# A change to a kernel

A Trainium2 kernel in raw Bass. Each change is traced through the code before it is run; then its result is given, and at the end why.

## The inputs

The reference program's inputs, by name, type and shape:

~~~text
x: float32 [4, 512, 256]
ctx_1024: float32 [4, 1024, 256]
itok_BxS_0_511: int32 [4, 512]
mask_SxS2_fk1: float32 [512, 1024]
L0_attn_Wq: float32 [256, 256]
L0_attn_Wk: float32 [256, 256]
L0_attn_Wv: float32 [256, 256]
L0_attn_Wo: float32 [256, 256]
L0_attn_bo: float32 [256]
L0_xattn_Wq: float32 [256, 256]
L0_xattn_Wkv: float32 [512, 256]
L0_xattn_Wo: float32 [256, 256]
L0_ffn_k0: bool [512, 1024]
L0_ffn_k1: bool [1024, 1024]
L0_ffn_k2: bool [1024, 256]
L0_ffn_s0: float32 []
L0_ffn_s1: float32 []
L0_ffn_s2: float32 []
L1_attn_Wq: float32 [1024, 256]
L1_attn_Wk: float32 [1024, 256]
L1_attn_Wv: float32 [1024, 256]
L1_attn_Wo: float32 [256, 1024]
L1_attn_q_gamma: float32 [64]
L1_attn_q_beta: float32 [64]
L1_attn_k_gamma: float32 [64]
L1_attn_k_beta: float32 [64]
L1_xattn_Wq: float32 [256, 256]
L1_xattn_bq: float32 [256]
L1_xattn_Wk: float32 [256, 256]
L1_xattn_bk: float32 [256]
L1_xattn_Wv: float32 [256, 256]
L1_xattn_bv: float32 [256]
L1_xattn_Wo: float32 [256, 256]
L1_xattn_bo: float32 [256]
L1_ffn_Wr: float32 [256, 8]
L1_ffn_br: float32 [8]
L1_ffn_W1: float32 [8, 256, 512]
L1_ffn_b1: float32 [8, 512]
L1_ffn_W2: float32 [8, 512, 256]
L1_ffn_b2: float32 [8, 256]
~~~

## The kernel

This version passes the check below. Parts that the changes do not touch are left out, as marked.

~~~python
from contextlib import ExitStack
import numpy as np
import concourse.bass as bass
from concourse import mybir
F32 = mybir.dt.float32
F32R = mybir.dt.float32r
I32 = mybir.dt.int32
U8 = mybir.dt.uint8
ALU = mybir.AluOpType
ACT = mybir.ActivationFunctionType
AX = mybir.AxisListType
P = 128
B, S, D = 4, 512, 256
SC = 1024
T, KD, CT = S // P, D // P, SC // P
H, HD = 16, D // 16
PADW = 32
WIN = 128
NOFF = 4
LH = 64
LD = H * LH
LM = LD // P
F = 1024
FM = F // P
E, ED = 8, 512
EM = ED // P
# ... lines 27 to 30 left out
class Stage:
# ... lines 32 to 35 left out
    def sem(self, name):
        s = self.ctx.enter_context(self.nc.semaphore(f"{self.name}_{name}"))
        self.sems.append(s)
        return s
    def sb(self, name, shape, dt=F32):
        return self.ctx.enter_context(self.nc.sbuf_tensor(f"{self.name}_{name}", shape, dt))
# ... lines 42 to 47 left out
class Chain:
    def __init__(self, eng, sem):
        self.eng, self.sem, self.n = eng, sem, 0
    def __call__(self, ins):
        self.n += 1
        ins.then_inc(self.sem, 1)
        self.eng.wait_ge(self.sem, self.n)
class Buffers:
    pass
def decoder(nc, a, out, n_batches=B, last_stage=99):
    top = ExitStack()
    def sb(name, shape, dt=F32):
        return top.enter_context(nc.sbuf_tensor(name, shape, dt))
    L = Buffers()
    L.kv_table = nc.dram_tensor("kv_table", [SC, 2 * D], F32).ap()
    L.scaled_mask = nc.dram_tensor("scaled_mask", [S, SC], F32).ap()
    L.PS = top.enter_context(nc.psum_tensor("PS", [P, 8 * 512], F32))
    L.ident = sb("ident", [P, P])
    L.ones = sb("ones", [1, P])
    L.eps = sb("eps", [P, 1])
    L.zero = sb("zero", [P, 1])
    L.sel = {n: sb(f"sel_{n}", [P, 4 * P], F32R) for n in ("q_hi", "q_lo", "k_hi", "k_lo")}
    L.window = sb("window", [P, 2 * P])
    L.causal = sb("causal", [P, P])
    L.a0q = sb("a0q", [P, KD, D])
    L.a0k = sb("a0k", [P, KD, D])
    L.a0v = sb("a0v", [P, KD, D])
    L.a0o = sb("a0o", [P, KD, D])
    L.a0bo = sb("a0bo", [1, D])
    L.x0q = sb("x0q", [P, KD, D])
    L.x0kv = sb("x0kv", [P, KD, 2 * D])
    L.x0o = sb("x0o", [P, KD, D])
    L.k0_words, L.k1_words, L.k2_words = (sb(n, [P, r, c // 4], I32) for n, r, c in (("k0", 2 * KD, F), ("k1", FM, F), ("k2", FM, D)))
    L.k0, L.k1, L.k2 = (w[:, :, :].bitcast(U8) for w in (L.k0_words, L.k1_words, L.k2_words))
    L.scales = sb("scales", [P, 4])
    L.a1q = sb("a1q", [P, KD, LD])
    L.a1k = sb("a1k", [P, KD, LD])
    L.a1v = sb("a1v", [P, KD, LD])
    L.a1o = sb("a1o", [P, LM, D])
    L.gains = sb("gains", [P, 4])
    L.k_gains = sb("k_gains", [P, 2, LH])
    L.x1q = sb("x1q", [P, KD, D])
    L.x1k = sb("x1k", [P, KD, D])
# ... lines 91 to 97 stand in the diff
    L.b1 = sb("b1", [P, E * EM])
    L.b2 = sb("b2", [E, D])
    L.x_tok = sb("x_tok", [P, T, D])
    L.x_T = sb("x_T", [P, KD, S])
    L.ctx_T = sb("ctx_T", [P, KD, SC])
    L.mixed = sb("mixed", [P, T, D])
    scale_mask(nc, a, L)
    setup(nc, a, L)
    with nc.Fori(0, n_batches) as b:
        load_batch(nc, a, b, L)
        with Stage(nc, "gat") as gs:
            context_table(nc, a, b, gs, L)
            window_attention(nc, gs, L)
            if last_stage >= 1:
# ... lines 112 to 119 stand in the diff
            linear_attention(nc, L)
        if last_stage >= 6:
# ... lines 122 to 129 stand in the diff
        mask = st.sb("mask", [P, T, SC])
        loaded, scaled, written = st.sem("loaded"), st.sem("scaled"), st.sem("written")
        with nc.Block("scale_mask") as block:
            @block.sync
            def _(sp):
                sp.dma_start(mask[:, :, :], a["mask_SxS2_fk1"].rearrange("(t p) n -> p t n", p=P)).then_inc(loaded, 16)
                sp.wait_ge(scaled, 1)
                sp.dma_start(L.scaled_mask.rearrange("(t p) n -> p t n", p=P), mask[:, :, :]).then_inc(written, 16)
                sp.wait_ge(written, 16)
            @block.vector
            def _(dve):
                dve.wait_ge(loaded, 16)
                nc.vector.tensor_scalar(mask[:, :, :], mask[:, :, :], NEG, None, ALU.mult).then_inc(scaled, 1)
def setup(nc, a, L):
    with Stage(nc, "set") as st:
        loads = [0]
        loaded, memset, piece, sel_done = st.sem("loaded"), st.sem("memset"), st.sem("const"), st.sem("sel_done")
        turned, copied_v, copied_s = st.sem("turned"), st.sem("copied_v"), st.sem("copied_s")
        vec = st.sem("vec")
# ... lines 149 to 170 left out
        direct += [
            (L.a0q[:, :, :], a["L0_attn_Wq"].rearrange("(k p) n -> p k n", p=P)),
            (L.a0k[:, :, :], a["L0_attn_Wk"].rearrange("(k p) n -> p k n", p=P)),
            (L.a0v[:, :, :], a["L0_attn_Wv"].rearrange("(k p) n -> p k n", p=P)),
            (L.a0o[:, :, :], a["L0_attn_Wo"].rearrange("(k p) n -> p k n", p=P)),
            (L.a0bo[:, :], a["L0_attn_bo"].rearrange("(a n) -> a n", a=1)),
# ... lines 177 to 183 stand in the diff
            (b1_rows[:, :], a["L1_ffn_b1"].rearrange("e (m p) -> (e m) p", p=P)),
            (L.b2[:, :], a["L1_ffn_b2"]),
        ]
        for i in range(3):
            direct.append((L.scales[:, i:i + 1], a[f"L0_ffn_s{i}"].rearrange("(a n) -> a n", a=1).to_broadcast((P, 1))))
        for i, n in enumerate(("q_gamma", "q_beta", "k_gamma", "k_beta")):
# ... lines 190 to 196 left out
        with small, nc.Block("setup") as block:
# ... lines 198 to 246 left out
            def _(dve):
# ... lines 248 to 270 left out
                for w in (L.a1q, L.a1k):
                    heads = w[:, :, :].rearrange("p k (h d) -> p (k h) d", d=LH)
# ... lines 273 to 275 left out
def bank_of(L, i, n=512):
    return L.PS[:, i * 512:i * 512 + n]
def load_batch(nc, a, b, L):
    with Stage(nc, "load") as st:
        ctx = st.sb("ctx", [P, CT, D])
        x_in, ctx_in, turned, cv, cs = (st.sem(n) for n in ("x_in", "ctx_in", "turned", "copied_v", "copied_s"))
        jobs = [([L.x_tok[:, t, k * P:(k + 1) * P] for k in range(KD)], L.x_T[:, :, t * P:(t + 1) * P]) for t in range(T)]
        jobs += [([ctx[:, t, k * P:(k + 1) * P] for k in range(KD)], L.ctx_T[:, :, t * P:(t + 1) * P]) for t in range(CT)]
        with nc.Block("load_batch") as block:
# ... lines 285 to 306 left out
            def _(dve):
                for n, (_, to) in enumerate(jobs):
                    if n % 2 == 0:
                        dve.wait_ge(turned, n + 1)
                        nc.vector.tensor_copy(to, bank_of(L, n % 4, 2 * P).rearrange("p (k n) -> p k n", k=2)).then_inc(cv, 1)
def store_batch(nc, b, out, x_tok):
    with Stage(nc, "store") as st:
        stored = st.sem("stored")
        with nc.Block("store_batch") as block:
            @block.sync
            def _(sp):
                sp.dma_start(out[bass.ds(b, 1), :, :].rearrange("a (t p) d -> p (a t) d", p=P), x_tok[:, :, :]).then_inc(stored, 16)
                sp.wait_ge(stored, 16)
def context_table(nc, a, b, gs, L):
    gs.selected = gs.sb("selected", [P, T, NOFF, 2 * D])
    gs.rows = gs.sb("rows", [P, NOFF, T], I32)
# ... lines 323 to 335 stand in the diff
                with nc.allow_non_contiguous_dma("token numbers, 2 KB"):
# ... lines 337 to 344 stand in the diff
                    if n >= 4:
                        pe.wait_ge(cs if n % 2 else cv, (n - 4) // 2 + 1)
                    for k in range(KD):
                        last = nc.tensor.matmul(bank_of(L, n % 4), L.ctx_T[:, k, n * P:(n + 1) * P], L.x0kv[:, k, :],
                                                start=(k == 0), stop=(k == KD - 1))
                    last.then_inc(made, 1)
            @block.scalar
            def _(act):
                for n in range(1, CT, 2):
                    act.wait_ge(made, n + 1)
                    nc.scalar.copy(kv[:, n, :], bank_of(L, n % 4)).then_inc(cs, 1)
            @block.vector
            def _(dve):
                step = Chain(dve, vec)
                for n in range(0, CT, 2):
                    dve.wait_ge(made, n + 1)
                    nc.vector.tensor_copy(kv[:, n, :], bank_of(L, n % 4)).then_inc(cv, 1)
                dve.wait_ge(tok_in, 16)
# ... lines 363 to 366 left out
                step(nc.vector.tensor_scalar(gs.lowest[:, :, :], shifted[:, :, :], 0.0, LOWEST, ALU.is_lt, ALU.mult))
                nc.vector.tensor_scalar(gs.rows[:, :, :].rearrange("p o t -> p t o"), shifted[:, :, :], 0.0, float(SC - 1),
                                        ALU.max, ALU.min).then_inc(gs.rows_done, 1)
def project_heads(nc, st, L, name, q, k, v, sync=None):
    plain = [(w, "qk"[w], m, c) for w in range(2) for m in range(KD) for c in range((q, k)[w][1].shape[2] // 512)]
    stack = [(w, "qk"[w], m, c) for w in range(2) for m in range(H // 2) for c in range((q, k)[w][1].shape[2] // 512)]
    NP, NS, NV = len(plain), len(stack), v[1].shape[2] // P
# ... lines 374 to 381 stand in the diff
            if sync is not None:
                block.sync(sync)
            @block.tensor
            def _(pe):
                for n, (w, _, m, c) in enumerate(plain):
                    if n >= 2:
                        pe.wait_ge(hi_done, n - 1)
                        pe.wait_ge(lo_done, n - 1)
                    weights, x = (q, k)[w][0:2]
                    for kt in range(KD):
                        last = nc.tensor.matmul(bank_of(L, n % 2), weights[:, kt, m * P:(m + 1) * P], x[:, kt, cols(c)], start=(kt == 0), stop=(kt == KD - 1))
# ... lines 393 to 404 stand in the diff
                for n, (w, what, m, c) in enumerate(stack):
                    if n >= 4:
                        pe.wait_ge(s_s if n % 2 else s_v, (n - 4) // 2 + 1)
# ... lines 408 to 410 left out
                    nc.tensor.matmul(o, L.sel[what + "_lo"][:, at], parts[w][1][:, m // 4, cols(c)], start=False, stop=True).then_inc(s_made, 1)
            @block.scalar
            def _(act):
# ... lines 414 to 422 stand in the diff
                        nc.scalar.copy((q, k)[w][3][:, m, cols(c)], bank_of(L, 2 + n % 4)).then_inc(s_s, 1)
            @block.vector
            def _(dve):
                for n, (w, _, m, c) in enumerate(plain):
# ... lines 427 to 435 stand in the diff
                        nc.vector.tensor_copy((q, k)[w][3][:, m, cols(c)], bank_of(L, 2 + n % 4)).then_inc(s_v, 1)
# ... lines 437 to 448 stand in the diff
        return keys(t)[1] * P
    def column(i):
# ... lines 451 to 454 left out
    def copy_turned(copy, eng, n, done):
        u, half = n // 2, n % 2
        nb = len(blocks(units[u][0])[half])
        eng.wait_ge(turned, n + 1)
        if u >= slots:
            eng.wait_ge(summed, (u - slots) // UG + 1)
        copy(pT[:, u % slots, half * nb:(half + 1) * nb, :], bank_of(L, 4 + half, nb * P).rearrange("p (c n) -> p c n", n=P)).then_inc(done, 1)
# ... lines 462 to 467 left out
    with nc.Block(name) as block:
# ... lines 469 to 475 left out
        def _(pe):
# ... lines 477 to 497 left out
            def mix(g, part):
                last_u = (g + 1) * UG - 1
                if part == 0:
                    pe.wait_ge(pT_v, last_u + 1)
                    pe.wait_ge(pT_s, last_u + 1)
                    pe.wait_ge(cleared, 2)
                    if g >= 2:
                        pe.wait_ge(normed, g - 1)
                t = units[last_u][0]
                first, nk = keys(t)
                for c in range(part * nk // PARTS, (part + 1) * nk // PARTS):
                    for j in range(4):
                        h = 4 * (g % (H // 4)) + j
                        slot = (g * UG + j // per_unit) % slots
                        last = nc.tensor.matmul(bank_of(L, 6 + g % 2)[j * PADW:j * PADW + HD, 0:P], v[:, first + c, h * HD:(h + 1) * HD],
                                                pT[:, slot, (j % per_unit) * nk + c, :], start=(c == 0), stop=(c == nk - 1))
                if part == PARTS - 1:
                    last.then_inc(summed, 1)
# ... lines 516 to 546 left out
        def _(dve):
# ... lines 548 to 558 left out
            for n in range(END):
                for g in groups_with_last(n - 4 - PARTS):
                    normalise(g)
                if n < NU:
# ... lines 563 to 568 left out
                    for i, h in enumerate(hs):
                        at = 2 * (n % 2) * 512 + column(i)
                        nc.vector.tensor_tensor_reduce(out=sc[n % 4][:, column(i):column(i) + width(t)], in0=L.PS[:, at:at + width(t)], in1=mask(t),
                                                       scale=1.0, scalar=LOWEST, op0=ALU.add, op1=ALU.max, accum_out=mx[:, t, h:h + 1]).then_inc(masked, 1)
                    if pool is not None:
                        negate(nc.vector, n)
                if 2 <= n < NU + 2:
                    copy_turned(nc.vector.tensor_copy, dve, 2 * (n - 2), pT_v)
def window_attention(nc, gs, L):
    with Stage(nc, "win") as st:
        qS, kS = st.sb("qS", [P, H // 2, S], F32R), st.sb("kS", [P, H // 2, S], F32R)
# ... lines 580 to 585 stand in the diff
                        out=gs.selected[:, t, o, :], out_offset=None, in_=L.kv_table,
                        in_offset=bass.IndirectOffsetOnAxis(ap=gs.rows[:, o, t:t + 1], axis=0)).then_inc(gs.gathered[t][o], 16)
        def keys(t):
# ... lines 589 to 591 left out
        project_heads(nc, st, L, "win_project", (L.a0q, L.x_T, no_bias, qS), (L.a0k, L.x_T, no_bias, kS), (L.a0v, L.x_T, None, v))
        sc = st.sb("sc", [P, 4, SC])
        attend(nc, st, L, "window", qS, kS, v, [sc[:, i, :] for i in range(4)], 4, keys, lambda t: L.window[:, 2 * P - P * keys(t)[1]:2 * P], 3, pool=gather)
def project_norm(nc, name, L, weight, bias):
    with Stage(nc, name) as st:
        mT = st.sb("mT", [P, T, KD, P])
        res = st.sb("res", [P, T, D])
        turned, mT_done, made = st.sem("turned"), st.sem("mT_done"), st.sem("made")
        tail = NormTail(nc, st, L, res, turned_banks=(6, 7))
        with nc.Block(name) as block:
            @block.tensor
            def _(pe):
                for t in range(T):
                    for k in range(KD):
                        last = nc.tensor.transpose(bank_of(L, t)[:, k * P:(k + 1) * P], L.mixed[:, t, k * P:(k + 1) * P], L.ident[:, :])
                    last.then_inc(turned, 1)
                for t in range(T):
                    pe.wait_ge(mT_done, t + 1)
                    o = bank_of(L, 4 + t % 2, D)
                    if t >= 2:
                        pe.wait_ge(tail.added, t - 1)
                    if bias is not None:
                        nc.tensor.matmul(o, L.ones[:, :], bias[:, :], start=True, stop=False)
                    for k in range(KD):
                        last = nc.tensor.matmul(o, mT[:, t, k, :], weight[:, k, :], start=(k == 0 and bias is None), stop=(k == KD - 1))
                    last.then_inc(made, 1)
                tail.turn(pe)
            @block.scalar
            def _(act):
                for t in range(T):
                    act.wait_ge(turned, t + 1)
                    nc.scalar.copy(mT[:, t, :, :], bank_of(L, t, KD * P).rearrange("p (k n) -> p k n", k=KD)).then_inc(mT_done, 1)
                tail.finish(act)
            @block.vector
            def _(dve):
                step = Chain(dve, tail.vec)
                for t in range(T):
                    dve.wait_ge(made, t + 1)
                    nc.vector.tensor_tensor(res[:, t, :], bank_of(L, 4 + t % 2, D), L.x_tok[:, t, :], ALU.add).then_inc(tail.added, 1)
                    dve.wait_ge(tail.added, t + 1)
                    tail.stats_of(step, t)
                    if t >= 1:
                        tail.norm(dve, t - 1)
                tail.norm(dve, T - 1)
class NormTail:
    def __init__(self, nc, st, L, res, turned_banks, turn_x=True):
        self.nc, self.L, self.res, self.banks = nc, L, res, turned_banks
        self.stats, self.mv = st.sb("stats", [P, T, 6]), st.sb("mv", [P, T, 2])
        self.std, self.rstd = st.sb("std", [P, T]), st.sb("rstd", [P, T])
        self.added, self.var_done, self.std_done, self.rstd_done, self.new_x, self.x_turned, self.xT_done, self.vec = (
            st.sem(n) for n in ("added", "var_done", "std_done", "rstd_done", "new_x", "x_turned", "xT_done", "vec"))
    def stats_of(self, step, t):
        step(self.nc.vector.bn_stats(self.stats[:, t, :], self.res[:, t, :]))
        self.nc.vector.bn_aggr(self.mv[:, t, :], self.stats[:, t, :]).then_inc(self.var_done, 1)
    def norm(self, dve, t):
        dve.wait_ge(self.std_done, t + 1)
        self.nc.vector.reciprocal(self.rstd[:, t:t + 1], self.std[:, t:t + 1]).then_inc(self.rstd_done, 1)
        dve.wait_ge(self.rstd_done, t + 1)
        self.nc.vector.tensor_scalar(self.L.x_tok[:, t, :], self.res[:, t, :], self.mv[:, t, 0:1], self.rstd[:, t:t + 1],
                                     ALU.subtract, ALU.mult).then_inc(self.new_x, 1)
    def turn_tile(self, pe, t, bank):
        pe.wait_ge(self.new_x, t + 1)
        for k in range(KD):
            last = self.nc.tensor.transpose(bank_of(self.L, bank)[:, k * P:(k + 1) * P],
                                            self.L.x_tok[:, t, k * P:(k + 1) * P], self.L.ident[:, :])
        last.then_inc(self.x_turned, 1)
    def root(self, act, t):
        act.wait_ge(self.var_done, t + 1)
        self.nc.scalar.activation(self.std[:, t:t + 1], self.mv[:, t, 1:2], ACT.Sqrt, bias=self.L.eps[:, :]).then_inc(self.std_done, 1)
    def copy_turned(self, act, t, bank):
        act.wait_ge(self.x_turned, t + 1)
        self.nc.scalar.copy(self.L.x_T[:, :, t * P:(t + 1) * P],
                            bank_of(self.L, bank, KD * P).rearrange("p (k n) -> p k n", k=KD)).then_inc(self.xT_done, 1)
# ... lines 665 to 669 left out
    def finish(self, act, turned=True):
        for t in range(T):
            self.root(act, t)
            if turned and t >= 1:
                self.copy_turned(act, t - 1, self.banks[(t - 1) % 2])
        if turned:
# ... lines 676 to 712 stand in the diff
                    for o in range(NOFF):
# ... lines 714 to 753 stand in the diff
        def pair(name, shape):
            return [st.sb(f"{name}_{w}", shape, F32R) for w in ("hi", "lo")]
        h1, h2 = pair("h1", [P, FM, S]), pair("h2", [P, FM, S])
        x2 = [h[:, 0:KD, :] for h in h2]
        w0 = st.sb("w0", [P, KD, F], F32R)
        w1 = st.sb("w1", [P, NR, FM, P], F32R)
        w2 = st.sb("w2", [P, FM, D], F32R)
        full = st.sb("full", [P, 4, S])
        w0_half = L.mixed[:, 0:2, :].rearrange("p m (k n) -> p m k n", k=KD)
        res = L.mixed
        names = ("w0_done", "w1_done", "w2_done", "x_hi", "x_lo", "made", "relued", "hi_done", "lo_done", "summed")
        w0_done, w1_done, w2_done, x_hi, x_lo, made, relued, hi_done, lo_done, summed = (st.sem(n) for n in names)
        tail = NormTail(nc, st, L, res, turned_banks=(6, 7))
# ... lines 767 to 846 left out
def linear_attention(nc, L):
    HM = LM // 2
    HW = LD // 2
    with Stage(nc, "lin") as st:
# ... lines 851 to 855 left out
        oT = st.sb("oT", [P, LM, P])
# ... lines 857 to 859 left out
        res = L.mixed
# ... lines 861 to 864 left out
        tail = NormTail(nc, st, L, res, turned_banks=None)
        def heads(ap):
            return ap.rearrange("p (h d) -> p h d", d=LH)
        with nc.Block("linear") as block:
            @block.tensor
            def _(pe):
# ... lines 871 to 910 left out
                def mix(t):
                    for half in range(2):
                        pe.wait_ge(v_done, 2 * t + half + 1)
                        pe.wait_ge(masked, 4 * t + 2 * half + 2)
                        if t >= 1:
                            pe.wait_ge(state_done, 4 * (t - 1) + 2 * half + 2)
                            pe.wait_ge(oT_done, 2 * (t - 1) + half + 1)
                        for i in range(HM):
                            m = half * HM + i
                            o = bank_of(L, 6 + half)[:, i * P:(i + 1) * P]
                            if t >= 1:
                                nc.tensor.matmul(o, state[:, m, :], qkT[:, 0, m, :], start=True, stop=False)
                            for j in range(2):
                                h = 2 * m + j
                                last = nc.tensor.matmul(o[j * LH:(j + 1) * LH, :], v[:, t % 2, h * LH:(h + 1) * LH], aT[:, half, j, i, :],
                                                        start=(t == 0), stop=True)
                        last.then_inc(mixed_in, 1)
# ... lines 928 to 935 left out
                def output(t):
                    pe.wait_ge(oT_done, 2 * t + 2)
                    pe.wait_ge(masked, 4 * t + 3)
                    for m in range(LM):
                        last = nc.tensor.matmul(bank_of(L, 4, D), oT[:, m, :], L.a1o[:, m, :], start=(m == 0), stop=(m == LM - 1))
                    last.then_inc(summed, 1)
# ... lines 942 to 964 left out
            def _(act):
# ... lines 966 to 971 left out
                def root(t, what):
                    for half in range(2):
                        n = 4 * t + 2 * what + half
                        act.wait_ge(sum_done, n + 1)
                        nc.scalar.activation(std[:, n, :], ssum[:, n, :], ACT.Sqrt, scale=1.0 / LH, bias=L.eps[:, :]).then_inc(rooted, 1)
                def norm(t, what):
                    for half in range(2):
                        square(t, what, half)
                    root(t, what)
# ... lines 981 to 1082 left out
def cross_attention(nc, a, L):
    with Stage(nc, "cross") as st:
        qS, kS = st.sb("qS", [P, H // 2, S], F32R), st.sb("kS", [P, H // 2, SC], F32R)
# ... lines 1086 to 1088 left out
        mask = st.sb("mask", [P, 2, SC])
        mask_in = [st.sem("mask_in0"), st.sem("mask_in1")]
        def load(sp, t):
            sp.dma_start(mask[:, t % 2, :], L.scaled_mask[t * P:(t + 1) * P, :]).then_inc(mask_in[t % 2], 16)
# ... lines 1093 to 1095 left out
        def load_rest(sp, masked):
            for t in range(2, T):
                sp.wait_ge(masked, H * (t - 1))
                load(sp, t)
        def mask_ready(dve, t, hs):
            if hs[0] == 0:
                dve.wait_ge(mask_in[t % 2], 16 * (t // 2 + 1))
        project_heads(nc, st, L, "cross_project", (L.x1q, L.x_T, bias_of(0), qS), (L.x1k, L.ctx_T, bias_of(1), kS),
# ... lines 1104 to 1112 stand in the diff
            return [st.sb(f"{name}_{w}", shape, F32R) for w in ("hi", "lo")]
        x2 = pair("x", [P, KD, S])
        w1, w2 = st.sb("w1", [P, 2, KD, ED]), st.sb("w2", [P, 2, EM, D])
        w1p, w2p = pair("w1", [P, 2, KD, ED]), pair("w2", [P, 2, EM, D])
        full = st.sb("full", [P, 4, S])
        hp = pair("h", [P, 2, EM, S])
        logit, prob, rest, top8, cw = (st.sb(n, [P, T, E]) for n in ("logit", "prob", "rest", "top8", "cw"))
        lmax, lden = st.sb("lmax", [P, T]), st.sb("lden", [P, T])
# ... lines 1121 to 1131 stand in the diff
                for e in range(E):
                    if e >= 2:
# ... lines 1134 to 1153 stand in the diff
                    o = bank_of(L, 4)[:, t * E:(t + 1) * E]
                    nc.tensor.matmul(o, L.ones[:, :], L.br[:, :], start=True, stop=False)
                    for k in range(KD):
                        last = nc.tensor.matmul(o, L.x_T[:, k, t * P:(t + 1) * P], L.wr[:, k, :], start=False, stop=(k == KD - 1))
                    last.then_inc(routed, 1)
                def up(e):
                    pe.wait_ge(w_lo, 2 * e + 1)
                    for m in range(EM):
# ... lines 1162 to 1168 left out
                        last.then_inc(made, 1)
# ... lines 1170 to 1187 left out
                for t in range(T):
                    pe.wait_ge(cwT_done, 1)
                    nc.tensor.matmul(bank_of(L, 6 + t % 2)[:, (t // 2) * D:(t // 2 + 1) * D], cwT[:, t, :], L.b2[:, :], start=True, stop=True).then_inc(biased, 1)
                pe.wait_ge(acc_done, T)
# ... lines 1192 to 1196 left out
            def _(act):
                def relu(n):
                    act.wait_ge(made, n + 1)
                    if n >= 4:
                        act.wait_ge(lo_done, n - 3)
                    nc.scalar.activation(full[:, n % 4, :], bank_of(L, n % 4), ACT.Relu, bias=L.b1[:, n:n + 1]).then_inc(relued, 1)
                    act.wait_ge(relued, n + 1)
                    e, m = n // EM, n % EM
# ... lines 1205 to 1221 stand in the diff
                for t in range(T):
                    nc.vector.tensor_scalar(logit[:, t, :], logit[:, t, :], lmax[:, t:t + 1], None, ALU.subtract).then_inc(shifted, 1)
                dve.wait_ge(exped, T)
                step(nc.vector.reciprocal(lden[:, :], lden[:, :]))
                for t in range(T):
                    step(nc.vector.tensor_scalar(prob[:, t, :], prob[:, t, :], lden[:, t:t + 1], None, ALU.mult))
# ... lines 1228 to 1230 left out
                    nc.vector.tensor_tensor(cw[:, t, :], prob[:, t, :], rest[:, t, :], ALU.subtract).then_inc(cw_done, 1)
                for t in range(T):
                    dve.wait_ge(biased, t + 1)
                for t in range(T):
                    nc.vector.tensor_tensor(acc[:, t, :], bank_of(L, 6 + t % 2)[:, (t // 2) * D:(t // 2 + 1) * D], L.x_tok[:, t, :], ALU.add).then_inc(acc_done, 1)
                def low(n):
                    dve.wait_ge(hi_done, n + 1)
                    e, m = n // EM, n % EM
                    nc.vector.tensor_tensor(hp[1][:, e % 2, m, :], full[:, n % 4, :], hp[0][:, e % 2, m, :].bitcast(F32), ALU.subtract).then_inc(lo_done, 1)
                def add(n):
# ... lines 1241 to 1285 left out
~~~

## The check

Each version is built for the chip and then run in the instruction-level simulator with its race detector on. The run must end, and the outputs must be finite and agree with the reference within bounds. A version can fail by a data race, a semaphore race, a deadlock, NaN or inf, wrong values, a read of memory that it has not written, or a refusal by the build. The simulator fills memory that was never written with NaN and refuses most reads of bytes that still belong to an earlier tile.

## Change 1, to the kernel above

~~~diff
--- before.py
+++ after.py
@@ -91,7 +91,7 @@
     L.x1v = sb("x1v", [P, KD, D])
     L.x1o = sb("x1o", [P, KD, D])
     L.x1bqk = sb("x1bqk", [P, 2, KD])
-    L.x1bv = sb("x1bv", [1, D])
+    L.x1bv = sb("x1bv", [P, D])
     L.x1bo = sb("x1bo", [1, D])
     L.wr = sb("wr", [P, KD, E])
     L.br = sb("br", [1, E])
@@ -112,8 +112,6 @@
                 project_norm(nc, "a0p", L, L.a0o, L.a0bo)
             if last_stage >= 3:
                 gather_attention(nc, gs, L)
-        if last_stage >= 3:
-            project_norm(nc, "x0p", L, L.x0o, None)
         if last_stage >= 4:
             sign_ffn(nc, L)
         if last_stage >= 5:
@@ -122,8 +120,9 @@
             cross_attention(nc, a, L)
             project_norm(nc, "x1p", L, L.x1o, L.x1bo)
         if last_stage >= 7:
-            experts(nc, a, L)
-        store_batch(nc, b, out, L.x_tok)
+            experts(nc, a, b, out, L)
+        else:
+            store_batch(nc, b, out, L.x_tok)
     top.close()
 def scale_mask(nc, a, L):
     with Stage(nc, "msk") as st:
@@ -177,7 +176,7 @@
             (L.k0_words[:, :, :], a["L0_ffn_k0"].rearrange("(k p) n -> p k n", p=P)),
             (L.k1_words[:, :, :], a["L0_ffn_k1"].rearrange("(k p) n -> p k n", p=P)),
             (L.k2_words[:, :, :], a["L0_ffn_k2"].rearrange("(k p) n -> p k n", p=P)),
-            (L.x1bv[:, :], a["L1_xattn_bv"].rearrange("(a n) -> a n", a=1)),
+            (L.x1bv[:, :], a["L1_xattn_bv"].rearrange("(a n) -> a n", a=1).to_broadcast((P, D))),
             (L.x1bo[:, :], a["L1_xattn_bo"].rearrange("(a n) -> a n", a=1)),
             (L.wr[:, :, :], a["L1_ffn_Wr"].rearrange("(k p) n -> p k n", p=P)),
             (L.br[:, :], a["L1_ffn_br"].rearrange("(a n) -> a n", a=1)),
@@ -323,13 +322,14 @@
     gs.keep = gs.sb("keep", [P, T, NOFF])
     gs.lowest = gs.sb("lowest", [P, T, NOFF])
     gs.rows_done = gs.sem("rows_done")
+    gs.written = gs.sem("written")
     gs.gathered = [[gs.sem(f"gathered{t}_{o}") for o in range(NOFF)] for t in range(T)]
     with Stage(nc, "tab") as st:
-        kv = st.sb("kv", [P, CT, 2 * D])
+        kv = gs.selected[:, 0:2, :, :].rearrange("p t o n -> p (t o) n")
         tok = st.sb("tok", [P, T], I32)
         tokf = st.sb("tokf", [P, T])
         shifted = st.sb("shifted", [P, T, NOFF])
-        tok_in, made, cv, cs, written, vec = (st.sem(n) for n in ("tok_in", "made", "copied_v", "copied_s", "written", "vec"))
+        tok_in, made, cv, cs, vec = (st.sem(n) for n in ("tok_in", "made", "copied_v", "copied_s", "vec"))
         with nc.Block("table") as block:
             @block.sync
             def _(sp):
@@ -337,8 +337,7 @@
                     sp.dma_start(tok[:, :], a["itok_BxS_0_511"][bass.ds(b, 1), :].rearrange("a (t p) -> p (a t)", p=P)).then_inc(tok_in, 16)
                 for n in range(CT):
                     sp.wait_ge(cs if n % 2 else cv, n // 2 + 1)
-                    sp.dma_start(L.kv_table[n * P:(n + 1) * P, :], kv[:, n, :]).then_inc(written, 16)
-                sp.wait_ge(written, 16 * CT)
+                    sp.dma_start(L.kv_table[n * P:(n + 1) * P, :], kv[:, n, :]).then_inc(gs.written, 16)
             @block.tensor
             def _(pe):
                 for n in range(CT):
@@ -374,8 +373,8 @@
     with ExitStack() as tmp:
         parts = [[tmp.enter_context(nc.sbuf_tensor(f"{name}_{n}_{w}", [P, KD, x[1].shape[2]], F32R)) for w in ("hi", "lo")]
                  for n, x in (("q", q), ("k", k))]
-        names = ("p_made", "hi_done", "lo_done", "v_made", "v_v", "v_s", "s_made", "s_v", "s_s")
-        p_made, hi_done, lo_done, v_made, v_v, v_s, s_made, s_v, s_s = (st.sem(n) for n in names)
+        names = ("p_made", "hi_done", "lo_done", "v_made", "v_done", "s_made", "s_v", "s_s")
+        p_made, hi_done, lo_done, v_made, v_done, s_made, s_v, s_s = (st.sem(n) for n in names)
         def cols(c):
             return slice(c * 512, (c + 1) * 512)
         with nc.Block(name) as block:
@@ -393,12 +392,10 @@
                     last.then_inc(p_made, 1)
                 for n in range(NV):
                     if n >= 2:
-                        pe.wait_ge(v_s if n % 2 else v_v, (n - 2) // 2 + 1)
+                        pe.wait_ge(v_done, n - 1)
                     o = bank_of(L, 6 + n % 2, D)
-                    if v[2] is not None:
-                        nc.tensor.matmul(o, L.ones[:, :], v[2][:, :], start=True, stop=False)
                     for kt in range(KD):
-                        last = nc.tensor.matmul(o, v[1][:, kt, n * P:(n + 1) * P], v[0][:, kt, :], start=(kt == 0 and v[2] is None), stop=(kt == KD - 1))
+                        last = nc.tensor.matmul(o, v[1][:, kt, n * P:(n + 1) * P], v[0][:, kt, :], start=(kt == 0), stop=(kt == KD - 1))
                     last.then_inc(v_made, 1)
                 pe.wait_ge(hi_done, NP)
                 pe.wait_ge(lo_done, NP)
@@ -414,9 +411,9 @@
                 for n, (w, _, m, c) in enumerate(plain):
                     act.wait_ge(p_made, n + 1)
                     nc.scalar.activation(parts[w][0][:, m, cols(c)], bank_of(L, n % 2), ACT.Identity, bias=(q, k)[w][2](m)).then_inc(hi_done, 1)
-                for n in range(1, NV, 2):
+                for n in range(NV if v[2] is None else 0):
                     act.wait_ge(v_made, n + 1)
-                    nc.scalar.copy(v[3][:, n, :], bank_of(L, 6 + n % 2, D)).then_inc(v_s, 1)
+                    nc.scalar.copy(v[3][:, n, :], bank_of(L, 6 + n % 2, D)).then_inc(v_done, 1)
                 for n, (w, _, m, c) in enumerate(stack):
                     if n % 2:
                         act.wait_ge(s_made, n + 1)
@@ -427,9 +424,9 @@
                     dve.wait_ge(hi_done, n + 1)
                     nc.vector.scalar_tensor_tensor(out=parts[w][1][:, m, cols(c)], in0=bank_of(L, n % 2), scalar=(q, k)[w][2](m),
                                                    in1=parts[w][0][:, m, cols(c)].bitcast(F32), op0=ALU.add, op1=ALU.subtract).then_inc(lo_done, 1)
-                for n in range(0, NV, 2):
+                for n in range(NV if v[2] is not None else 0):
                     dve.wait_ge(v_made, n + 1)
-                    nc.vector.tensor_copy(v[3][:, n, :], bank_of(L, 6 + n % 2, D)).then_inc(v_v, 1)
+                    nc.vector.tensor_tensor(v[3][:, n, :], bank_of(L, 6 + n % 2, D), v[2][:, :], ALU.add).then_inc(v_done, 1)
                 for n, (w, _, m, c) in enumerate(stack):
                     if n % 2 == 0:
                         dve.wait_ge(s_made, n + 1)
@@ -437,12 +434,12 @@
 def attend(nc, st, L, name, qS, kS, v, sc, per_unit, keys, mask, slots, sync=None, pool=None, before=None):
     units = [(t, range(h, h + per_unit)) for t in range(T) for h in range(0, H, per_unit)]
     NU, UG = len(units), 4 // per_unit
-    PARTS = 2 if UG > 1 else 1
+    PARTS = 3 if UG > 1 else 1
     END = NU + 4 + PARTS
     W = SC // per_unit
     pT = st.sb("pT", [P, slots, CT, P])
-    oT = st.sb("oT", [P, 2, P])
-    mx, nmx, den, rden = (st.sb(n, [P, T, H]) for n in ("mx", "nmx", "den", "rden"))
+    oT = L.x_T[:, 0, 0:2 * P].rearrange("p (i n) -> p i n", i=2)
+    mx, nmx, den, rden = (L.x_T[:, 1, i * T * H:(i + 1) * T * H].rearrange("p (t h) -> p t h", t=T) for i in range(4))
     names = ("cleared", "scored", "masked", "bias", "exped", "turned", "pT_v", "pT_s", "summed", "oT_done", "back", "normed", "vec")
     cleared, scored, masked, bias, exped, turned, pT_v, pT_s, summed, oT_done, back, normed, vec = (st.sem(n) for n in names)
     def width(t):
@@ -580,6 +577,7 @@
         v = st.sb("v", [P, T, D])
         def gather(pool):
             pool.wait_ge(gs.rows_done, 1)
+            pool.wait_ge(gs.written, 16 * CT)
             for t in range(T):
                 for o in range(NOFF):
                     nc.gpsimd.indirect_dma_start(
@@ -676,37 +674,63 @@
             self.copy_turned(act, T - 1, self.banks[(T - 1) % 2])
 def gather_attention(nc, gs, L):
     with Stage(nc, "gatt") as st:
-        q = st.sb("q", [P, 2, D])
+        q = st.sb("q", [P, T, D])
         pk, pv = st.sb("pk", [P, 2, NOFF, D]), st.sb("pv", [P, 2, NOFF, D])
-        s = st.sb("s", [P, T, NOFF, H])
+        s, e = (st.sb(n, [P, T, NOFF, H]) for n in ("s", "e"))
         m, den, rden = (st.sb(n, [P, T, H]) for n in ("m", "den", "rden"))
-        e = st.sb("e", [P, T, NOFF, H])
-        made, q_done, centred, exped, weighted, summed, vec = (
-            st.sem(n) for n in ("made", "q_done", "centred", "exped", "weighted", "summed", "vec"))
+        mT = st.sb("mT", [P, T, KD, P])
+        res = st.sb("res", [P, T, D])
+        made, q_done, centred, exped, shares, weighted, mixed_in, mT_done, summed = (
+            st.sem(n) for n in ("made", "q_done", "centred", "exped", "shares", "weighted", "mixed_in", "mT_done", "summed"))
+        tail = NormTail(nc, st, L, res, turned_banks=None)
         def heads(ap):
             return ap.rearrange("p o (h d) -> p (o h) d", d=HD)
         with nc.Block("gather_attention") as block:
             @block.tensor
             def _(pe):
                 for t in range(T):
-                    if t >= 2:
-                        pe.wait_ge(q_done, t - 1)
                     for k in range(KD):
-                        last = nc.tensor.matmul(bank_of(L, t % 2, D), L.x_T[:, k, t * P:(t + 1) * P], L.x0q[:, k, :],
+                        last = nc.tensor.matmul(bank_of(L, t, D), L.x_T[:, k, t * P:(t + 1) * P], L.x0q[:, k, :],
                                                 start=(k == 0), stop=(k == KD - 1))
                     last.then_inc(made, 1)
+                def mix(t):
+                    pe.wait_ge(weighted, t + 1)
+                    if t >= 2:
+                        pe.wait_ge(mT_done, t - 1)
+                    for k in range(KD):
+                        for o in range(NOFF):
+                            last = nc.tensor.matmul(bank_of(L, 4 + t % 2)[:, k * P:(k + 1) * P], pv[:, t % 2, o, k * P:(k + 1) * P], L.ident[:, :],
+                                                    start=(o == 0), stop=(o == NOFF - 1))
+                    last.then_inc(mixed_in, 1)
+                def output(t):
+                    pe.wait_ge(mT_done, t + 1)
+                    if t >= 2:
+                        pe.wait_ge(tail.added, t - 1)
+                    for k in range(KD):
+                        last = nc.tensor.matmul(bank_of(L, 6 + t % 2, D), mT[:, t, k, :], L.x0o[:, k, :], start=(k == 0), stop=(k == KD - 1))
+                    last.then_inc(summed, 1)
+                for n in range(T + 3):
+                    if n >= 3:
+                        tail.turn_tile(pe, n - 3, n - 3)
+                    if n < T:
+                        mix(n)
+                        output(n)
             @block.scalar
             def _(act):
                 for t in range(T):
                     act.wait_ge(made, t + 1)
-                    if t >= 2:
-                        act.wait_ge(centred, t - 1)
-                    nc.scalar.mul(q[:, t % 2, :], bank_of(L, t % 2, D), HD ** -0.5).then_inc(q_done, 1)
-                    if t >= 1:
-                        act.wait_ge(centred, t)
-                        nc.scalar.activation(e[:, t - 1, :, :], s[:, t - 1, :, :], ACT.Exp).then_inc(exped, 1)
-                act.wait_ge(centred, T)
-                nc.scalar.activation(e[:, T - 1, :, :], s[:, T - 1, :, :], ACT.Exp).then_inc(exped, 1)
+                    nc.scalar.mul(q[:, t, :], bank_of(L, t, D), HD ** -0.5).then_inc(q_done, 1)
+                for n in range(T + 3):
+                    if n < T:
+                        act.wait_ge(centred, n + 1)
+                        nc.scalar.activation(e[:, n, :, :], s[:, n, :, :], ACT.Exp).then_inc(exped, 1)
+                    if 1 <= n <= T:
+                        act.wait_ge(mixed_in, n)
+                        nc.scalar.copy(mT[:, n - 1, :, :], bank_of(L, 4 + (n - 1) % 2, KD * P).rearrange("p (k n) -> p k n", k=KD)).then_inc(mT_done, 1)
+                    if 2 <= n <= T + 1:
+                        tail.root(act, n - 2)
+                    if n >= 3:
+                        tail.copy_turned(act, n - 3, n - 3)
             @block.gpsimd
             def _(pool):
                 for t in range(T):
@@ -714,40 +738,46 @@
                         pool.wait_ge(gs.gathered[t][o], 16)
                 nc.gpsimd.dma_reset()
                 for t in range(T):
-                    pool.wait_ge(exped, t + 1)
+                    pool.wait_ge(shares, t + 1)
                     if t >= 2:
-                        pool.wait_ge(summed, t - 1)
+                        pool.wait_ge(mixed_in, t - 1)
                     nc.gpsimd.tensor_tensor(
                         pv[:, t % 2, :, :].rearrange("p o (h d) -> p o h d", d=HD), gs.selected[:, t, :, D:2 * D].rearrange("p o (h d) -> p o h d", d=HD),
                         e[:, t, :, :].rearrange("p o (h a) -> p o h a", a=1).to_broadcast((P, NOFF, H, HD)), ALU.mult).then_inc(weighted, 1)
             @block.vector
             def _(dve):
-                step = Chain(dve, vec)
-                def out(t):
+                step = Chain(dve, tail.vec)
+                def over_rows(ap):
+                    return ap.rearrange("p (a h) -> p a h", a=1).to_broadcast((P, NOFF, H))
+                def share(t):
                     dve.wait_ge(exped, t + 1)
                     step(nc.vector.tensor_reduce(den[:, t, :], e[:, t, :, :].rearrange("p o h -> p h o"), AX.X, ALU.add))
                     step(nc.vector.reciprocal(rden[:, t, :], den[:, t, :]))
-                    dve.wait_ge(weighted, t + 1)
-                    nc.vector.tensor_reduce(L.mixed[:, t, :], pv[:, t % 2, :, :].rearrange("p o n -> p n o"), AX.X, ALU.add).then_inc(summed, 1)
-                    dve.wait_ge(summed, t + 1)
-                    view = L.mixed[:, t, :].rearrange("p (h d) -> p h d", d=HD)
-                    step(nc.vector.tensor_tensor(view, view, rden[:, t, :].rearrange("p (h a) -> p h a", a=1).to_broadcast((P, H, HD)), ALU.mult))
-                for t in range(T):
-                    dve.wait_ge(q_done, t + 1)
-                    for o in range(NOFF):
-                        dve.wait_ge(gs.gathered[t][o], 16)
-                    step(nc.vector.tensor_tensor(pk[:, t % 2, :, :], gs.selected[:, t, :, 0:D],
-                                                 q[:, t % 2, :].rearrange("p (a n) -> p a n", a=1).to_broadcast((P, NOFF, D)), ALU.mult))
-                    step(nc.vector.tensor_reduce(s[:, t, :, :], heads(pk[:, t % 2, :, :]), AX.X, ALU.add))
-                    for mask, op in ((gs.keep, ALU.mult), (gs.lowest, ALU.add)):
-                        step(nc.vector.tensor_tensor(s[:, t, :, :], s[:, t, :, :],
-                                                     mask[:, t, :].rearrange("p (o a) -> p o a", a=1).to_broadcast((P, NOFF, H)), op))
-                    step(nc.vector.tensor_reduce(m[:, t, :], s[:, t, :, :].rearrange("p o h -> p h o"), AX.X, ALU.max))
-                    nc.vector.tensor_tensor(s[:, t, :, :], s[:, t, :, :],
-                                            m[:, t, :].rearrange("p (a h) -> p a h", a=1).to_broadcast((P, NOFF, H)), ALU.subtract).then_inc(centred, 1)
-                    if t >= 1:
-                        out(t - 1)
-                out(T - 1)
+                    nc.vector.tensor_tensor(e[:, t, :, :], e[:, t, :, :], over_rows(rden[:, t, :]), ALU.mult).then_inc(shares, 1)
+                for n in range(T + 3):
+                    if n < T:
+                        dve.wait_ge(q_done, n + 1)
+                        for o in range(NOFF):
+                            dve.wait_ge(gs.gathered[n][o], 16)
+                        step(nc.vector.tensor_tensor(pk[:, n % 2, :, :], gs.selected[:, n, :, 0:D],
+                                                     q[:, n, :].rearrange("p (a n) -> p a n", a=1).to_broadcast((P, NOFF, D)), ALU.mult))
+                    if 1 <= n <= T:
+                        share(n - 1)
+                    if n < T:
+                        step(nc.vector.tensor_reduce(s[:, n, :, :], heads(pk[:, n % 2, :, :]), AX.X, ALU.add))
+                        for mask, op in ((gs.keep, ALU.mult), (gs.lowest, ALU.add)):
+                            step(nc.vector.tensor_tensor(s[:, n, :, :], s[:, n, :, :],
+                                                         mask[:, n, :].rearrange("p (o a) -> p o a", a=1).to_broadcast((P, NOFF, H)), op))
+                        step(nc.vector.tensor_reduce(m[:, n, :], s[:, n, :, :].rearrange("p o h -> p h o"), AX.X, ALU.max))
+                        nc.vector.tensor_tensor(s[:, n, :, :], s[:, n, :, :], over_rows(m[:, n, :]), ALU.subtract).then_inc(centred, 1)
+                    if 2 <= n <= T + 1:
+                        t = n - 2
+                        dve.wait_ge(summed, t + 1)
+                        nc.vector.tensor_tensor(res[:, t, :], bank_of(L, 6 + t % 2, D), L.x_tok[:, t, :], ALU.add).then_inc(tail.added, 1)
+                        dve.wait_ge(tail.added, t + 1)
+                        tail.stats_of(step, t)
+                    if n >= 3:
+                        tail.norm(dve, n - 3)
 def sign_ffn(nc, L):
     NR = 3
     with Stage(nc, "ffn") as st:
@@ -1104,9 +1134,9 @@
                       (L.x1v, L.ctx_T, L.x1bv, v), sync=load_first)
         rest = st.sb("sc", [P, 2, SC])
         sc = [L.ctx_T[:, 0, :], L.ctx_T[:, 1, :], rest[:, 0, :], rest[:, 1, :]]
-        attend(nc, st, L, "cross", qS, kS, v, sc, 1, lambda t: (0, CT), lambda t: mask[:, t % 2, :], 6,
+        attend(nc, st, L, "cross", qS, kS, v, sc, 1, lambda t: (0, CT), lambda t: mask[:, t % 2, :], 7,
                sync=load_rest, before=mask_ready)
-def experts(nc, a, L):
+def experts(nc, a, b, out, L):
     PROD = ((0, 1), (1, 0), (0, 0))
     with Stage(nc, "moe") as st:
         def pair(name, shape):
@@ -1121,11 +1151,12 @@
         cwT = st.sb("cwT", [E, T, P])
         acc = L.mixed
         w_in = [st.sem("w_in0"), st.sem("w_in1")]
-        names = ("x_hi", "x_lo", "w_hi", "w_lo", "routed", "shifted", "exped", "cw_done", "cw_turned", "cwT_done", "biased", "acc_done",
+        names = ("x_hi", "x_lo", "w1_hi", "w2_hi", "w_lo", "routed", "shifted", "exped", "cw_done", "cw_turned", "cwT_done", "biased", "acc_done",
                  "made", "relued", "hi_done", "lo_done", "summed")
-        (x_hi, x_lo, w_hi, w_lo, routed, shifted, exped, cw_done, cw_turned, cwT_done, biased, acc_done,
+        (x_hi, x_lo, w1_hi, w2_hi, w_lo, routed, shifted, exped, cw_done, cw_turned, cwT_done, biased, acc_done,
          made, relued, hi_done, lo_done, summed) = (st.sem(n) for n in names)
         tail = NormTail(nc, st, L, acc, turned_banks=None)
+        stored = st.sem("stored")
         with nc.Block("experts") as block:
             @block.sync
             def _(sp):
@@ -1134,20 +1165,24 @@
                         sp.wait_ge(w_lo, 2 * (e - 1))
                     sp.dma_start(w1[:, e % 2, :, :], a["L1_ffn_W1"][e].rearrange("(k p) n -> p k n", p=P)).then_inc(w_in[e % 2], 16)
                     sp.dma_start(w2[:, e % 2, :, :], a["L1_ffn_W2"][e].rearrange("(k p) n -> p k n", p=P)).then_inc(w_in[e % 2], 16)
+                for t in range(T):
+                    sp.wait_ge(tail.new_x, t + 1)
+                    sp.dma_start(out[bass.ds(b, 1), t * P:(t + 1) * P, :].rearrange("a p d -> p (a d)"), L.x_tok[:, t, :]).then_inc(stored, 16)
+                sp.wait_ge(stored, 16 * T)
             @block.gpsimd
             def _(pool):
-                nc.gpsimd.tensor_copy(x2[0][:, :, :], L.x_T[:, :, :]).then_inc(x_hi, 1)
-                pool.wait_ge(x_hi, 1)
-                nc.gpsimd.tensor_tensor(x2[1][:, :, :], L.x_T[:, :, :], x2[0][:, :, :].bitcast(F32), ALU.subtract).then_inc(x_lo, 1)
                 for e in range(E):
                     pool.wait_ge(w_in[e % 2], 32 * (e // 2 + 1))
                     s = e % 2
-                    for n, (w, wp) in enumerate(((w1, w1p), (w2, w2p))):
-                        if e >= 2:
-                            pool.wait_ge(summed if n else made, EM * (e - 1))
-                        nc.gpsimd.tensor_copy(wp[0][:, s, :, :], w[:, s, :, :]).then_inc(w_hi, 1)
-                        pool.wait_ge(w_hi, 2 * e + n + 1)
-                        nc.gpsimd.tensor_tensor(wp[1][:, s, :, :], w[:, s, :, :], wp[0][:, s, :, :].bitcast(F32), ALU.subtract).then_inc(w_lo, 1)
+                    if e >= 2:
+                        pool.wait_ge(made, EM * (e - 1))
+                    pool.wait_ge(w1_hi, e + 1)
+                    nc.gpsimd.tensor_tensor(w1p[1][:, s, :, :], w1[:, s, :, :], w1p[0][:, s, :, :].bitcast(F32), ALU.subtract).then_inc(w_lo, 1)
+                    if e >= 2:
+                        pool.wait_ge(summed, EM * (e - 1))
+                    nc.gpsimd.tensor_copy(w2p[0][:, s, :, :], w2[:, s, :, :]).then_inc(w2_hi, 1)
+                    pool.wait_ge(w2_hi, e + 1)
+                    nc.gpsimd.tensor_tensor(w2p[1][:, s, :, :], w2[:, s, :, :], w2p[0][:, s, :, :].bitcast(F32), ALU.subtract).then_inc(w_lo, 1)
             @block.tensor
             def _(pe):
                 for t in range(T):
@@ -1205,17 +1240,28 @@
                     if e >= 2:
                         act.wait_ge(summed, T * (e - 1))
                     nc.scalar.copy(hp[0][:, e % 2, m, :], full[:, n % 4, :]).then_inc(hi_done, 1)
+                def high(e):
+                    act.wait_ge(w_in[e % 2], 32 * (e // 2 + 1))
+                    if e >= 2:
+                        act.wait_ge(made, EM * (e - 1))
+                    nc.scalar.copy(w1p[0][:, e % 2, :, :], w1[:, e % 2, :, :]).then_inc(w1_hi, 1)
+                nc.scalar.copy(x2[0][:, :, :], L.x_T[:, :, :]).then_inc(x_hi, 1)
+                high(0)
                 for t in range(T):
                     act.wait_ge(shifted, t + 1)
                     nc.scalar.activation(prob[:, t, :], logit[:, t, :], ACT.Exp, accum_out=lden[:, t:t + 1]).then_inc(exped, 1)
                 act.wait_ge(cw_turned, T)
                 nc.scalar.copy(cwT[:, :, :], bank_of(L, 5)[0:E, :].rearrange("e (t p) -> e t p", p=P)).then_inc(cwT_done, 1)
                 for n in range(E * EM):
+                    if n % EM == 0 and n // EM + 1 < E:
+                        high(n // EM + 1)
                     relu(n)
                 tail.finish(act, turned=False)
             @block.vector
             def _(dve):
                 step = Chain(dve, tail.vec)
+                dve.wait_ge(x_hi, 1)
+                nc.vector.tensor_tensor(x2[1][:, :, :], L.x_T[:, :, :], x2[0][:, :, :].bitcast(F32), ALU.subtract).then_inc(x_lo, 1)
                 dve.wait_ge(routed, T)
                 step(nc.vector.tensor_copy(logit[:, :, :], bank_of(L, 4, T * E).rearrange("p (t e) -> p t e", e=E)))
                 step(nc.vector.tensor_reduce(lmax[:, :], logit[:, :, :], AX.X, ALU.max))
~~~

### Trace

1. Hunks in order.
 - `x1bv` becomes `[P, D]`, filled by a broadcast DMA.
 - The `x0p` project_norm call goes, and `experts` takes `b, out` and stores by itself.
 - `context_table`: `kv` becomes a view of `gs.selected[:, 0:2]`, and `written` moves to `gs` without its wait in the block.
 - `project_heads`: `v_done` replaces `v_v`/`v_s`, and the v bias is added on Vector (banks 6, 7).
 - `attend`: `PARTS` 3; `oT, mx, nmx, den, rden` move into `L.x_T`.
 - `gather` waits on `gs.written`.
 - `gather_attention`: projection and norm are fused in; banks 0-3, 4/5, 6/7.
 - Cross slots go from 6 to 7.
 - `experts`: `w1_hi`, `w2_hi`, `stored`; the splits move to Scalar and Vector.

2. `x1bv`. The source is `[1, D]` broadcast to (P, D), the destination `[P, D]`. A DMA source may repeat. A one-partition tile already took its 1024 bytes on all partitions, so space is unchanged.

3. `kv` view. `selected[:, 0:2, :, :]` is [P, 2, 4, 512], giving 8 rows of 512 for CT = 8. Can a gather overwrite `kv` before its store has read it? The removed `sp.wait_ge(written, 16 * CT)` was the old order. Now pool runs `pool.wait_ge(gs.written, 16 * CT)`, which is 128, before its first `indirect_dma_start`. Eight DMAs of 16 total exactly 128, so no partial count meets it. The same wait orders the DRAM reads of `kv_table`. The semaphore and the bytes belong to `gs`, which outlives stage "tab". In the next batch the table stores follow gathers already awaited through `gs.gathered`.

4. `project_heads` v. PE at n = 2 waits `v_done` >= 1 and reuses bank 6; at n = 7 it waits >= 6, item 5 read from bank 7. One engine increments in order: Scalar when `v[2] is None` (window), Vector otherwise (cross). Both reach that loop after `plain`, which PE also finishes first. The Vector add has one PSUM input, and its SBUF bias row starts at partition 0.

5. `x_T` as scratch. Offsets are 4 * 64 = 256 of 512 floats in row 1, and 256 of 512 in row 0. Who still reads `x_T`? The projections do, in an earlier Block; the pass between blocks is what lets `tmp`'s memory be reused too. Afterwards window is followed by `a0p`, and cross by `x1p`; both read `L.mixed` and rebuild `x_T` through `tail.turn` and `tail.finish`. That closes it for a full run.

6. `PARTS` 3, cross. nk = 8 splits 0-2, 2-5, 5-8, covering every c, with start at c = 0 and stop at 7. The four j lie in four quadrants, so their zero regions are separate, as the Trainium skill's PSUM page gives. `copy_turned` for u = 7 waits `summed` >= 1: slot 0 belongs to group 0. u = 11 needs group 1. On Vector u = 7 is copied at trip 9; with 6 slots u = 6 was copied at trip 8, so slots and parts each moved by one. `END` = NU + 7, and the last normalise falls at trip NU + 6. PE's scheduling of parts is left out.

7. Space. Cross: qS 16384, kS 32768, mask 8192, `sc` 8192, pT 28672, and v at CT rows 8192: 102400 bytes. Is that beyond the limit? Sign FFN already holds h1/h2 65536, w0 8192, w1 12288, w2 8192, full 8192 = 102400, plus a NormTail, over the same top-level buffers. Apart from cross lines left out, cross is no larger than a stage that fits.

8. `gather_attention` order, by hand. PE fills banks 0-3 with q. Vector n = 0 gives centred 1; Scalar exps 0. Vector n = 1: share(0), centred 2. Pool weights 0; PE mix(0), then `output(0)` blocks on mT_done 1. Scalar trip 1 exps 1, then copies mT 0: released. Vector n = 2: share(1), centred 3, then waits summed 1: met. Scalar trip 2: exp 2, mT copy 1, root(0) after var_done 1. Vector n = 3: share(2), centred 4, summed 2, norm(0) after std_done 1. PE n = 3 starts with turn_tile(0), needing new_x 1, which Vector's n = 3 gives without PE's n = 3. Scalar trip 3: exp 3, mT copy 2, root(1), then copy_turned(0). Vector n = 4: share(3), summed 3, norm(1). PE mix(3) needs shares 4 through pool, given at Vector n = 4 before any wait on it; Scalar trip 4 copies mT 3. Trips 5 and 6 drain summed 4, root(3), norm(3), copy_turned(3). No cycle.

9. Its hazards. mix(2) reuses bank 4 after mT_done >= 1; output(2) reuses bank 6 after added >= 1. pv slot 0 at t = 2 waits mixed_in 1. turn_tile(0) reuses bank 0 after new_x, which follows q_done on Vector. In mix, k = 1's start clears bank 4's bits, but k = 0's sum is already complete and only read. `pv.T @ ident` summed over o is the transposed mix; `x0o` needs just that layout. e is divided in place before pool reads it (`shares`). `x_T` is rewritten only after the q matmuls, which precede the transposes on PE.

10. Experts, `high(e)`. w1p[0] of e = 2 is written at n = 4 after `made` >= 4, expert 0's ups. It also waits `w_in[0]` >= 64, whose loads need w_lo >= 2, pool's expert 0, already fed by `high(0)`. At e = 7: w_lo >= 12, pool through expert 5, needing summed >= 16, downs 0-3, while Scalar has finished relu through 5. No cycle in printed lines. Is w1 overwritten while Scalar copies it? Pool waits `w1_hi` before raising w_lo, and sp waits w_lo. PE's wait at `2 * e + 1` covers Scalar's w1p[0] by the same chain. Whether an omitted line names `w_hi` cannot be seen.

11. x2. Scalar writes hi, Vector waits x_hi 1 and writes lo; neither needs a later PE result.

12. Store. sp waits `new_x` t + 1, then stores tile t; `stored` 64 is awaited before the stage ends, so the next load cannot overwrite `x_tok`. The view `"a p d -> p (a d)"` joins a size-1 axis with d; indices are right, and the Trainium skill does not say how such a join is built.

13. Weighing. No printed line leaves an access unordered or a cycle. The riskiest new access is the gather over `kv`'s bytes, closed by `pool.wait_ge(gs.written, 16 * CT)`. Residual doubt lies in the size-1 join and omitted lines. A pass is expected.

Verdict before the run: it passes the check (chance of passing: 83 in 100).

### Result

The version passed the check.

## Why change 1 passed

A near version deadlocked:

~~~text
DeadlockException: Deadlock detected!
simulate(): machine quiescent with 19 timeline(s) still parked — deadlock:
  core 0 I-1960: parked on SemWait { wait: SyncWait { sync_type: semaphore, id: 178, ant_name: Some("gatt_mT_done"), wait_mode: sem_ge_imm, wait_value: Some(4), wait_reg: None }, receive_overhead_ns: 12 }
  core 0 I-2004: parked on SemWait { wait: SyncWait { sync_type: semaphore, id: 185, ant_name: Some("gatt_x_turned"), wait_mode: sem_ge_imm, wait_value: Some(1), wait_reg: None }, receive_overhead_ns: 8 }
[cut]
~~~

From that version to this one:

~~~diff
--- before.py
+++ after.py
@@ -711,9 +711,9 @@
                     last.then_inc(summed, 1)
                 for n in range(T + 3):
+                    if n >= 3:
+                        tail.turn_tile(pe, n - 3, n - 3)
                     if n < T:
                         mix(n)
                         output(n)
-                    if n >= 3:
-                        tail.turn_tile(pe, n - 3, n - 3)
             @block.scalar
             def _(act):
~~~

In `gather_attention` PE and Scalar each run `for n in range(T + 3)` in program order, each waiting on the other. What keeps it right is that PE issues `tail.turn_tile(pe, n - 3, n - 3)` before `mix(n)` and `output(n)`.

At n = 3 Scalar copies mT tile 2, so `mT_done` is 3, and ends in `tail.copy_turned(act, n - 3, n - 3)`, which waits for `x_turned` 1. Only its next trip raises `mT_done` to 4. PE's `output(3)` waits for `mT_done` 4.

With `turn_tile` last, PE stands in `output(3)` and never issues the transposes that raise `x_turned`. The near run's message shows these two waits: `gatt_mT_done` at 4 (I-1960) and `gatt_x_turned` at 1 (I-2004). It does not name the engines; by the code they are PE and Scalar.

With `turn_tile` first, PE needs only `new_x` 1. Vector gives it in its own n = 3 by `tail.norm(dve, n - 3)`, after `std_done` 1 from Scalar's trip 2 and `summed` 2 from PE's n = 1. Nothing there depends on PE's n = 3.

The deciding rule comes from the code: a wait must not stand ahead, in its engine's stream, of the increment that its own release depends on.

On a chip. No chip run of this version is shown, and a pass in the simulator leaves that open.

The trace in hindsight. The forecast was right. Step 8 decided it: "PE n = 3 starts with turn_tile(0), needing new_x 1, which Vector's n = 3 gives without PE's n = 3" is the order that the near version reversed. Step 13 ranked another access as the riskiest.

No step that the verdict rests on is false. Step 1's summary "the splits move to Scalar and Vector" is too broad: `x2` and the high half of `w1` move, while the low half of `w1` and both halves of `w2` stay in the `block.gpsimd` stream.

Step 5 rested on the unprinted body of `tail.turn` and on a guess about the pass between blocks. Step 6 left PE's scheduling of the parts to omitted lines. Step 7 assumed the omitted cross buffers were small. Step 10 left one omitted use open. For the build and the simulator, the pass settles these, and the doubt in step 12 about the size-1 join.

To carry over. When a projection and its norm are fused into staggered loops on several engines, trace the trip where the last tile's work meets the first tile's tail. Check that no engine waits there ahead of the instruction that its own release depends on.
